# Deeper staging ring for the FFN weight tiles in the first phase: raw-weight buffer, its load semaphores and the load schedule

A Trainium2 kernel in raw Bass, reviewed for correctness before it was run.

## The reference

~~~python
import numpy as np
import jax
import jax.numpy as jnp
def _softmax(x, axis=-1):
    return jax.nn.softmax(x, axis=axis)
def _gelu(x):
    return jax.nn.gelu(x, approximate=True)
def _silu(x):
    return jax.nn.silu(x)
def _sigmoid(x):
    return jax.nn.sigmoid(x)
def _layernorm(x, axis=-1, eps=1e-05):
    m = jnp.mean(x, axis=axis, keepdims=True)
    v = jnp.var(x, axis=axis, keepdims=True)
    return (x - m) / jnp.sqrt(v + eps)
def _scatter_add(tgt, idx, src, axis=0):
    return tgt.at[idx].add(src)
def _segment_sum(src, seg, n):
    return jax.ops.segment_sum(src, seg, n)
kernel_name = 'mk_flamingo_gated_d2_seqx_r8_498774'
def setup_inputs(seed: int=0):
    np.random.seed(seed)
    _w = jnp.asarray
    def _rec_inputs():
        import jax
        import jax.numpy as jnp
        _rk = jax.random.key(seed)
        x = 0.0001212 + 1 * jax.random.normal(jax.random.fold_in(_rk, 1), (8, 128, 512), jnp.float32)
        _lenS = 128 - jax.random.randint(jax.random.fold_in(_rk, 7), (8,), 0, max(1, 128 // 4) + 1, jnp.int32)
        _lenS2 = 128 - jax.random.randint(jax.random.fold_in(_rk, 8), (8,), 0, max(1, 128 // 4) + 1, jnp.int32)
        _ctx_4096P = jax.random.normal(jax.random.fold_in(_rk, 11), (8, 16, 512), jnp.float32)
        _ctx_4096c = jax.random.dirichlet(jax.random.fold_in(_rk, 511), 0.3 * jnp.ones((16,), jnp.float32), (8, 128))
        _ctx_4096t = jnp.einsum('bsk,bkd->bsd', _ctx_4096c, _ctx_4096P)
        _ctx_4096t = _ctx_4096t * jax.lax.rsqrt(jnp.mean(jnp.square(_ctx_4096t)) + 1e-12) * 0.953939
        ctx_4096 = -0.000125008 + 0.999885 * (_ctx_4096t + 0.3 * jax.random.normal(jax.random.fold_in(_rk, 611), (8, 128, 512), jnp.float32))
        _validS = jnp.arange(128)[None, :] < _lenS[:, None]
        _validS2 = jnp.arange(128)[None, :] < _lenS2[:, None]
        _causal = jnp.tril(jnp.ones((128, 128), dtype=bool))
        mask_BxSxS2_ff1 = jnp.where(jnp.ones((8, 128, 128), dtype=bool), 1.0, 0.0).astype(jnp.float32)
        _g = jax.random.normal(jax.random.fold_in(_rk, 9001), (2, 2), jnp.float32)
        _g = jnp.sign(_g) * jnp.maximum(jnp.abs(_g), 1.0) + (_g == 0) * 1.0
        g_xattn = _g[0]
        g_ffn = _g[1]
        return (x, ctx_4096, mask_BxSxS2_ff1, g_xattn, g_ffn)
    x, ctx_4096, mask_BxSxS2_ff1, g_xattn, g_ffn = _rec_inputs()
    def _L0_xattn_setup():
        import jax, jax.numpy as jnp
        import numpy as np
        N, C, S = (16, 64, 512)
        rng = jax.random.key(seed)
        k1, k2, k3 = jax.random.split(rng, 3)
        return {'key': jax.random.normal(k1, (N, C, S), dtype=jnp.float32), 'value': jax.random.normal(k2, (N, C, S), dtype=jnp.float32), 'query': jax.random.normal(k3, (N, C, S), dtype=jnp.float32)}
    _L0_xattn_all = _L0_xattn_setup()
    _L0_xattn_in = {k: v for k, v in _L0_xattn_all.items() if k in ()}
    del _L0_xattn_all
    def _L0_ffn_setup():
        import jax, jax.numpy as jnp
        import numpy as np
        BLOCK = 32
        EMAX = 2
        def _quant_elem(x, mbits):
            emin = 0.0
            max_norm = (2.0 - 2.0 ** (-mbits)) * 2.0 ** EMAX
            ax = jnp.abs(x)
            e = jnp.floor(jnp.log2(jnp.maximum(ax, 2.0 ** (-30))))
            e = jnp.maximum(e, emin)
            step = jnp.exp2(e - mbits)
            q = jnp.round(x / step) * step
            return jnp.clip(q, -max_norm, max_norm)
        def _mx_quant(x, mbits):
            s = x.shape
            xb = x.reshape(s[:-1] + (s[-1] // BLOCK, BLOCK))
            amax = jnp.max(jnp.abs(xb), axis=-1, keepdims=True)
            shared_exp = jnp.floor(jnp.log2(jnp.where(amax > 0, amax, 1.0))) - EMAX
            scale = jnp.exp2(shared_exp)
            q = _quant_elem(xb / scale, mbits) * scale
            return q.reshape(s)
        def _mx_linear(x, w):
            xq = _mx_quant(x, 3)
            wq = _mx_quant(w, 1)
            return jnp.matmul(xq, wq.T)
        key = jax.random.key(seed)
        k1, k2, k3, k4 = jax.random.split(key, 4)
        B, L, H, I = (2, 256, 512, 1376)
        return {'x': jax.random.normal(k1, (B, L, H), dtype=jnp.float32), 'w_gate': jax.random.normal(k2, (I, H), dtype=jnp.float32) * 0.02, 'w_up': jax.random.normal(k3, (I, H), dtype=jnp.float32) * 0.02, 'w_down': jax.random.normal(k4, (H, I), dtype=jnp.float32) * 0.02}
    _L0_ffn_all = _L0_ffn_setup()
    _L0_ffn_in = {k: v for k, v in _L0_ffn_all.items() if k in ('w_gate', 'w_up', 'w_down')}
    del _L0_ffn_all
    def _L1_xattn_setup():
        import jax, jax.numpy as jnp
        import numpy as np
        N_Q_HEADS = 32
        N_KV_HEADS = 8
        D_MODEL = 512
        D_K = 128
        D_V = 128
        ROPE_BASE = 10000.0
        def _rope(x):
            d = x.shape[-1]
            s = x.shape[2]
            inv_freq = 1.0 / ROPE_BASE ** (jnp.arange(0, d, 2, dtype=jnp.float32) / d)
            ang = jnp.arange(s, dtype=jnp.float32)[:, None] * inv_freq[None, :]
            cos = jnp.concatenate([jnp.cos(ang), jnp.cos(ang)], axis=-1)[None, None]
            sin = jnp.concatenate([jnp.sin(ang), jnp.sin(ang)], axis=-1)[None, None]
            x1, x2 = (x[..., :d // 2], x[..., d // 2:])
            rot = jnp.concatenate([-x2, x1], axis=-1)
            return x * cos + rot * sin
        key = jax.random.key(seed)
        ks = jax.random.split(key, 8)
        bs, s = (2, 128)
        inp = {'query': jax.random.normal(ks[0], (bs, s, D_MODEL), dtype=jnp.float32), 'key': jax.random.normal(ks[1], (bs, s, D_MODEL), dtype=jnp.float32), 'value': jax.random.normal(ks[2], (bs, s, D_MODEL), dtype=jnp.float32), 'mask': jnp.ones((bs, s, s), dtype=jnp.float32), 'wq': jax.random.normal(ks[3], (D_MODEL, N_Q_HEADS * D_K), dtype=jnp.float32) * 0.02, 'wk': jax.random.normal(ks[4], (D_MODEL, N_KV_HEADS * D_K), dtype=jnp.float32) * 0.02, 'wv': jax.random.normal(ks[5], (D_MODEL, N_KV_HEADS * D_V), dtype=jnp.float32) * 0.02, 'wo': jax.random.normal(ks[6], (N_Q_HEADS * D_V, D_MODEL), dtype=jnp.float32) * 0.02}
        return inp
    _L1_xattn_all = _L1_xattn_setup()
    _L1_xattn_in = {k: v for k, v in _L1_xattn_all.items() if k in ('wq', 'wk', 'wv', 'wo')}
    del _L1_xattn_all
    def _L1_ffn_setup():
        import jax, jax.numpy as jnp
        import numpy as np
        def sparsemax(z):
            E = z.shape[-1]
            z_sorted = -jnp.sort(-z, axis=-1)
            z_cum = jnp.cumsum(z_sorted, axis=-1)
            k = jnp.arange(1, E + 1, dtype=z.dtype)
            support = 1.0 + k * z_sorted > z_cum
            k_z = jnp.sum(support, axis=-1, keepdims=True)
            tau_sum = jnp.take_along_axis(z_cum, k_z.astype(jnp.int32) - 1, axis=-1)
            tau = (tau_sum - 1.0) / k_z.astype(z.dtype)
            return jnp.maximum(z - tau, 0.0)
        key = jax.random.key(seed)
        ks = jax.random.split(key, 6)
        B, S, D_IN, D_OUT, E, R = (8, 256, 512, 512, 8, 16)
        x = jax.random.normal(ks[0], (B, S, D_IN), dtype=jnp.float32)
        W_base = jax.random.normal(ks[1], (D_OUT, D_IN), dtype=jnp.float32) * D_IN ** (-0.5)
        b_base = jax.random.normal(ks[2], (D_OUT,), dtype=jnp.float32) * 0.01
        W_router = jax.random.normal(ks[3], (E, D_IN), dtype=jnp.float32) * D_IN ** (-0.5)
        b_router = jnp.zeros((E,), dtype=jnp.float32)
        lora_A = jax.random.normal(ks[4], (E, D_IN, R), dtype=jnp.float32) * D_IN ** (-0.5)
        lora_B = jnp.zeros((E, R, D_OUT), dtype=jnp.float32)
        return {'x': x, 'W_base': W_base, 'b_base': b_base, 'W_router': W_router, 'b_router': b_router, 'lora_A': lora_A, 'lora_B': lora_B}
    _L1_ffn_all = _L1_ffn_setup()
    _L1_ffn_in = {k: v for k, v in _L1_ffn_all.items() if k in ('W_base', 'b_base', 'W_router', 'b_router', 'lora_A', 'lora_B')}
    del _L1_ffn_all
    return {'x': x, 'ctx_4096': ctx_4096, 'mask_BxSxS2_ff1': mask_BxSxS2_ff1, 'g_xattn': g_xattn, 'g_ffn': g_ffn, 'L0_ffn_w_gate': _L0_ffn_in['w_gate'], 'L0_ffn_w_up': _L0_ffn_in['w_up'], 'L0_ffn_w_down': _L0_ffn_in['w_down'], 'L1_xattn_wq': _L1_xattn_in['wq'], 'L1_xattn_wk': _L1_xattn_in['wk'], 'L1_xattn_wv': _L1_xattn_in['wv'], 'L1_xattn_wo': _L1_xattn_in['wo'], 'L1_ffn_W_base': _L1_ffn_in['W_base'], 'L1_ffn_b_base': _L1_ffn_in['b_base'], 'L1_ffn_W_router': _L1_ffn_in['W_router'], 'L1_ffn_b_router': _L1_ffn_in['b_router'], 'L1_ffn_lora_A': _L1_ffn_in['lora_A'], 'L1_ffn_lora_B': _L1_ffn_in['lora_B']}
def reference(x, ctx_4096, mask_BxSxS2_ff1, g_xattn, g_ffn, L0_ffn_w_gate, L0_ffn_w_up, L0_ffn_w_down, L1_xattn_wq, L1_xattn_wk, L1_xattn_wv, L1_xattn_wo, L1_ffn_W_base, L1_ffn_b_base, L1_ffn_W_router, L1_ffn_b_router, L1_ffn_lora_A, L1_ffn_lora_B):
    import jax
    import jax.numpy as jnp
    def _L0_xattn_ref(key, value, query):
        import jax, jax.numpy as jnp
        import numpy as np
        N, C, S = (16, 64, 512)
        KC = key.shape[1]
        sim = jnp.einsum('ncs,nds->ncd', key, query) * KC ** (-0.5)
        sim = jax.nn.softmax(sim, axis=1)
        context = jnp.einsum('ncd,nds->ncs', sim, value)
        return context
    def _L0_ffn_ref(x, w_gate, w_up, w_down):
        import jax, jax.numpy as jnp
        import numpy as np
        BLOCK = 32
        EMAX = 2
        def _quant_elem(x, mbits):
            emin = 0.0
            max_norm = (2.0 - 2.0 ** (-mbits)) * 2.0 ** EMAX
            ax = jnp.abs(x)
            e = jnp.floor(jnp.log2(jnp.maximum(ax, 2.0 ** (-30))))
            e = jnp.maximum(e, emin)
            step = jnp.exp2(e - mbits)
            q = jnp.round(x / step) * step
            return jnp.clip(q, -max_norm, max_norm)
        def _mx_quant(x, mbits):
            s = x.shape
            xb = x.reshape(s[:-1] + (s[-1] // BLOCK, BLOCK))
            amax = jnp.max(jnp.abs(xb), axis=-1, keepdims=True)
            shared_exp = jnp.floor(jnp.log2(jnp.where(amax > 0, amax, 1.0))) - EMAX
            scale = jnp.exp2(shared_exp)
            q = _quant_elem(xb / scale, mbits) * scale
            return q.reshape(s)
        def _mx_linear(x, w):
            xq = _mx_quant(x, 3)
            wq = _mx_quant(w, 1)
            return jnp.matmul(xq, wq.T)
        gate = _mx_linear(x, w_gate)
        up = _mx_linear(x, w_up)
        inter = jax.nn.silu(gate) * up
        return _mx_linear(inter, w_down)
    def _L1_xattn_ref(query, key, value, mask, wq, wk, wv, wo):
        import jax, jax.numpy as jnp
        import numpy as np
        N_Q_HEADS = 32
        N_KV_HEADS = 8
        D_MODEL = 512
        D_K = 128
        D_V = 128
        ROPE_BASE = 10000.0
        def _rope(x):
            d = x.shape[-1]
            s = x.shape[2]
            inv_freq = 1.0 / ROPE_BASE ** (jnp.arange(0, d, 2, dtype=jnp.float32) / d)
            ang = jnp.arange(s, dtype=jnp.float32)[:, None] * inv_freq[None, :]
            cos = jnp.concatenate([jnp.cos(ang), jnp.cos(ang)], axis=-1)[None, None]
            sin = jnp.concatenate([jnp.sin(ang), jnp.sin(ang)], axis=-1)[None, None]
            x1, x2 = (x[..., :d // 2], x[..., d // 2:])
            rot = jnp.concatenate([-x2, x1], axis=-1)
            return x * cos + rot * sin
        bs, s, _ = query.shape
        g = N_Q_HEADS // N_KV_HEADS
        q = (query @ wq).reshape(bs, s, N_Q_HEADS, D_K).transpose(0, 2, 1, 3)
        k = (key @ wk).reshape(bs, s, N_KV_HEADS, D_K).transpose(0, 2, 1, 3)
        v = (value @ wv).reshape(bs, s, N_KV_HEADS, D_V).transpose(0, 2, 1, 3)
        q = _rope(q)
        k = _rope(k)
        scale = jnp.sqrt(jnp.float32(D_K))
        qg = q.reshape(bs, N_KV_HEADS, g, s, D_K)
        scores = jnp.einsum('bhgqd,bhkd->bhgqk', qg, k) / scale
        masked = jnp.where(mask[:, None, None].astype(bool), scores, -1000000000.0)
        w = jax.nn.softmax(masked, axis=-1)
        out = jnp.einsum('bhgqk,bhkd->bhgqd', w, v)
        out = out.reshape(bs, N_Q_HEADS, s, D_V).transpose(0, 2, 1, 3).reshape(bs, s, N_Q_HEADS * D_V)
        return out @ wo
    def _L1_ffn_ref(x, W_base, b_base, W_router, b_router, lora_A, lora_B):
        import jax, jax.numpy as jnp
        import numpy as np
        def sparsemax(z):
            E = z.shape[-1]
            z_sorted = -jnp.sort(-z, axis=-1)
            z_cum = jnp.cumsum(z_sorted, axis=-1)
            k = jnp.arange(1, E + 1, dtype=z.dtype)
            support = 1.0 + k * z_sorted > z_cum
            k_z = jnp.sum(support, axis=-1, keepdims=True)
            tau_sum = jnp.take_along_axis(z_cum, k_z.astype(jnp.int32) - 1, axis=-1)
            tau = (tau_sum - 1.0) / k_z.astype(z.dtype)
            return jnp.maximum(z - tau, 0.0)
        base_out = jnp.einsum('bsd,od->bso', x, W_base) + b_base
        logits = jnp.einsum('bsd,ed->bse', x, W_router) + b_router
        weights = sparsemax(logits)
        h = jnp.einsum('bsd,edr->bser', x, lora_A)
        expert_out = jnp.einsum('bser,bse,ero->bso', h, weights, lora_B)
        return base_out + expert_out
    x = x + jnp.tanh(g_xattn[0]) * _L0_xattn_ref(ctx_4096, ctx_4096, _layernorm(x, axis=-1))
    x = x + jnp.tanh(g_ffn[0]) * _L0_ffn_ref(_layernorm(x, axis=-1), L0_ffn_w_gate, L0_ffn_w_up, L0_ffn_w_down)
    x = x + jnp.tanh(g_xattn[1]) * _L1_xattn_ref(_layernorm(x, axis=-1), ctx_4096, ctx_4096, mask_BxSxS2_ff1, L1_xattn_wq, L1_xattn_wk, L1_xattn_wv, L1_xattn_wo)
    x = x + jnp.tanh(g_ffn[1]) * _L1_ffn_ref(_layernorm(x, axis=-1), L1_ffn_W_base, L1_ffn_b_base, L1_ffn_W_router, L1_ffn_b_router, L1_ffn_lora_A, L1_ffn_lora_B)
    return x
_drawn_inputs = setup_inputs
def setup_inputs(seed=0):
    import zlib
    import numpy as np
    out = dict(_drawn_inputs(seed))
    spreads = {'g_ffn': (-1.0, 0.2), 'L1_ffn_b_router': (0.0, 0.29), 'L1_ffn_lora_B': (0.0, 0.1)}
    factors = {'L1_xattn_wq': 3.918, 'L1_xattn_wk': 3.899, 'L1_ffn_b_base': 8.0}
    for name, (base, spread) in spreads.items():
        noise = np.random.default_rng([zlib.crc32(name.encode()), seed]).standard_normal(out[name].shape)
        drawn = base * np.exp(spread * noise) if base else spread * noise
        out[name] = jnp.asarray(drawn.astype(out[name].dtype))
    for name, factor in factors.items():
        out[name] = (out[name] * factor).astype(out[name].dtype)
    return out
~~~

## The kernel before

This version passed the check below.

Parts that the change does not touch are left out, as marked.

~~~python
from contextlib import ExitStack
import concourse.bass as bass
from concourse import mybir
from concourse.alu_op_type import AluOpType as ALU
ACT = mybir.ActivationFunctionType
F32 = mybir.dt.float32
F32R = mybir.dt.float32r
BF16 = mybir.dt.bfloat16
FP8 = mybir.dt.float8e4
I32 = mybir.dt.int32
AX_X = mybir.AxisListType.X
P = 128
B = 8
S = 128
T = B * S
D = 512
C = D // P
HQ, G, DH = 32, 8, 128
R = HQ // G
HALF = T // 2
INTER = 1376
IC = -(-INTER // P)
ILAST = INTER - (IC - 1) * P
BLK = 32
E, RANK = 8, 16
EPS = 1e-5
EXP_BITS = 0x7F800000
TINY = 2.0 ** -100
L0_SCALE = float(S) ** -0.5
L1_SCALE = float(DH) ** -0.5
BIG = 1.5e38
def build(nc, x, ctx_in, mask, g_xattn, g_ffn, w_gate, w_up, w_down, wq, wk, wv, wo,
          W_base, b_base, W_router, b_router, lora_A, lora_B, table, out):
    kt_dram = nc.dram_tensor("kt_scratch", (G, DH, T), F32).ap()
    v_dram = nc.dram_tensor("v_scratch", (B, S, G * DH), F32).ap()
    xf = x
    root = ExitStack()
    with root:
        def sem(name):
            return root.enter_context(nc.semaphore(name))
        def alloc(stack, name, shape, dt):
            return stack.enter_context(nc.sbuf_tensor(name, shape, dt))
        def bank(stack, name, shape, dt):
            return stack.enter_context(nc.psum_tensor(name, shape, dt))
        tab = alloc(root, "tab", [P, 3, P], F32)
        ident, cos_t, sin_t = tab[:, 0, :], tab[:, 1, :], tab[:, 2, :]
        ident16 = alloc(root, "ident16", [P, P], BF16)
        gates = alloc(root, "gates", [P, 4], F32)
        tg = alloc(root, "tg", [P, 4], F32)
        neg_half = alloc(root, "neg_half", [P, 1], F32)
        x_res = alloc(root, "x_res", [P, B, D], F32)
        mask_lim = alloc(root, "mask_lim", [P, B, S], F32)
        xT_hi = alloc(root, "xT_hi", [P, C, T], F32R)
        xT_lo = alloc(root, "xT_lo", [P, C, T], F32R)
        stats = alloc(root, "stats", [P, 2, 6], F32)
        mv = alloc(root, "mv", [P, 2, 2], F32)
        ve = alloc(root, "ve", [P, 2, 2], F32)
        rn = alloc(root, "rn", [P, 2, 2], F32)
        xn = alloc(root, "xn", [P, D], F32)
        s_tab, s_gates, s_mask = sem("s_tab"), sem("s_gates"), sem("s_mask")
        s_x = [sem(f"s_x{b}") for b in range(B)]
        s_ctx = [sem(f"s_ctx{b}") for b in range(B)]
        s_tg, s_const = sem("s_tg"), sem("s_const")
        s_dve = sem("s_dve")
        s_var, s_root, s_rstd, s_applied = sem("s_var"), sem("s_root"), sem("s_rstd"), sem("s_applied")
        def product3(pe, out_ap, lhs, rhs, start=True, stop=True):
            pe.matmul(out_ap, lhs[0], rhs[0], start=start, stop=False)
            pe.matmul(out_ap, lhs[0], rhs[1], start=False, stop=False)
            return pe.matmul(out_ap, lhs[1], rhs[0], start=False, stop=stop)
        def need(eng, s, value):
            if not isinstance(value, int) or value > 0:
                eng.wait_ge(s, value)
        dve_n = [0]
        def mark(ins):
            dve_n[0] += 1
            ins.then_inc(s_dve, 1)
            return dve_n[0]
        def link(dve, ins):
            dve.wait_ge(s_dve, mark(ins))
        def by_chunk(ap):
            return ap.rearrange("p (c s) -> p c s", c=C)
        ln_n = [0, 0, 0]
        ln_slot = [[0, 0], [0, 0]]
        def ln_stats(dve, src, slot=0):
            need(dve, s_rstd, ln_slot[0][slot])
            link(dve, dve.bn_stats(stats[:, slot, :], src))
            link(dve, dve.bn_aggr(mv[:, slot, :], stats[:, slot, :]))
            dve.tensor_scalar(ve[:, slot, 0:1], mv[:, slot, 1:2], EPS, None, ALU.add).then_inc(s_var, 1)
            dve.tensor_scalar(ve[:, slot, 1:2], mv[:, slot, 0:1], -1.0, None, ALU.mult).then_inc(s_var, 1)
            ln_n[0] += 1
            ln_slot[0][slot] = ln_n[0]
        def ln_root(pool, slot=0):
            need(pool, s_applied, ln_slot[1][slot])
            ln_n[1] += 1
            ln_slot[1][slot] = ln_n[1]
            pool.wait_ge(s_var, 2 * ln_n[1])
            pool.tensor_tensor(rn[:, slot, 0:1], ve[:, slot, 0:1], neg_half[:, :], ALU.pow).then_inc(s_root, 1)
            pool.wait_ge(s_root, ln_n[1])
            pool.tensor_tensor(rn[:, slot, 1:2], ve[:, slot, 1:2], rn[:, slot, 0:1], ALU.mult).then_inc(s_rstd, 1)
        def ln_apply(act, src, dst, slot=0):
            ln_n[2] += 1
            act.wait_ge(s_rstd, ln_n[2])
            act.activation(dst, src, ACT.Identity, bias=rn[:, slot, 1:2], scale=rn[:, slot, 0:1]).then_inc(s_applied, 1)
        with ExitStack() as mid:
            wguT = alloc(mid, "wguT", [P, 2, C, INTER], BF16)
            wdT = alloc(mid, "wdT", [P, IC, D], BF16)
            with ExitStack() as st:
                ctx_sb = alloc(st, "ctx_sb", [P, B, D], F32)
                kv_raw = alloc(st, "kv_raw", [P, 2, C, 512], F32)
                kv_hi = alloc(st, "kv_hi", [P, 2, C, 512], F32R)
                kv_lo = alloc(st, "kv_lo", [P, 2, C, 512], F32R)
                xb_hi = alloc(st, "xb_hi", [P, C, P], F32R)
                xb_lo = alloc(st, "xb_lo", [P, C, P], F32R)
                sim_p = alloc(st, "sim_p", [P, P], F32)
                sim_n = alloc(st, "sim_n", [P, P], F32)
                sm = alloc(st, "sm", [P, 4], F32)
                k_swap = alloc(st, "k_swap", [P, HALF], F32)
                k_t1 = alloc(st, "k_t1", [P, HALF], F32)
                k_t2 = alloc(st, "k_t2", [P, HALF], F32)
                k_rot = alloc(st, "k_rot", [P, HALF], F32)
                v_out = alloc(st, "v_out", [P, 512], F32)
                WQ = INTER
                w_raw = alloc(st, "w_raw", [P, 2, WQ], F32)
                w_u = alloc(st, "w_u", [P, 2, WQ], F32)
                w_m = alloc(st, "w_m", [P, WQ], F32)
                w_q = alloc(st, "w_q", [P, 2, WQ], BF16)
                NB = INTER // BLK
                w_amax = alloc(st, "w_amax", [P, NB], F32)
                w_s = alloc(st, "w_s", [P, 3, NB], F32)
                w_rs = alloc(st, "w_rs", [P, 3, NB], F32)
                bk = bank(st, "a_bk", [P, 512], F32)
                bv = bank(st, "a_bv", [P, 512], F32)
                bt = bank(st, "a_bt", [P, 512], F32)
                bs = bank(st, "a_bs", [P, 512], F32)
                bo = bank(st, "a_bo", [P, 512], F32)
                bw = [bank(st, f"a_bw{i}", [P, 1024], BF16) for i in range(2)]
                bc = bank(st, "a_bc", [P, 512], F32)
                s_kvraw = [sem("s_kraw"), sem("s_vraw")]
                s_kvhi, s_kvlo = sem("s_kvhi"), sem("s_kvlo")
                s_ctT, s_cthi, s_ctlo = sem("s_ctT"), sem("s_cthi"), sem("s_ctlo")
                s_kmm, s_kswap, s_kt1, s_kt2, s_krot = (sem(n) for n in ("s_kmm", "s_kswap", "s_kt1", "s_kt2", "s_krot"))
                s_vmm, s_vev = sem("s_vmm"), sem("s_vev")
                s_kst, s_vst = sem("s_kst"), sem("s_vst")
                s_xT, s_xhi, s_xlo = (sem(n) for n in ("s_xT", "s_xhi", "s_xlo"))
                s_sim, s_max, s_exp, s_pn, s_av, s_res = (sem(n) for n in ("s_sim", "s_max", "s_exp", "s_pn", "s_av", "s_res"))
                s_wraw = [sem("s_wraw0"), sem("s_wraw1")]
                s_wsc, s_wu, s_wr, s_wq, s_wT, s_wTc = (sem(n) for n in ("s_wsc", "s_wu", "s_wr", "s_wq", "s_wT", "s_wTc"))
                blk = st.enter_context(nc.Block())
                NT = IC + C
                UNITS = 16
                KV0 = 2
                STEPS = UNITS + KV0
                def by_batch(buf):
                    return buf[:, :].rearrange("p (b s) -> p b s", s=S)
                def over_batches(tab_ap):
                    return tab_ap.unsqueeze(1).broadcast_to([P, B // 2, S])
                def tile_rows(t):
                    return ILAST if t == IC - 1 else P
                def w_view(buf, t, k=None):
                    n = 2 * D if t < IC else INTER
                    return buf[0:tile_rows(t), 0:n].rearrange("p (n k) -> p n k", k=BLK)
                def blocks_of(t):
                    return (2 * D if t < IC else INTER) // BLK
                def scale_view(s_ap, t):
                    return s_ap[0:tile_rows(t), 0:blocks_of(t)].unsqueeze(2).broadcast_to([tile_rows(t), blocks_of(t), BLK])
                @blk.sync
                def _(sp):
                    sp.dma_start(tab[:, :, :], table.rearrange("p (a n) -> p a n", a=3)).then_inc(s_tab, 16)
                    sp.dma_start(gates[:, 0:2], g_xattn.rearrange("(a n) -> a n", a=1).broadcast_to([P, 2])).then_inc(s_gates, 16)
                    sp.dma_start(gates[:, 2:4], g_ffn.rearrange("(a n) -> a n", a=1).broadcast_to([P, 2])).then_inc(s_gates, 16)
                    def load_w(t):
                        if t >= 2:
                            sp.wait_ge(s_wu, t - 1)
                            sp.wait_ge(s_wsc, t - 1)
                        r = tile_rows(t)
                        if t < IC:
                            for j, w in enumerate((w_gate, w_up)):
                                sp.dma_start(w_raw[0:r, t % 2, j * D:(j + 1) * D], w[t * P:t * P + r, :])\
                                  .then_inc(s_wraw[t % 2], 16)
                        else:
                            m = t - IC
                            for j in range(2):
                                h = INTER // 2
                                sp.dma_start(w_raw[:, t % 2, j * h:(j + 1) * h],
                                             w_down[m * P:(m + 1) * P, j * h:(j + 1) * h]).then_inc(s_wraw[t % 2], 16)
                    def load_kv(c):
                        for j, w in enumerate((wk, wv)):
                            if c:
                                sp.wait_ge(s_kvlo, 2 * C)
                            sp.dma_start(kv_raw[:, j, :, :],
                                         w[:, c * 512:(c + 1) * 512].rearrange("(k p) n -> p k n", p=P)).then_inc(s_kvraw[j], 16)
                    load_w(0)
                    sp.dma_start(x_res[:, 0, :], xf[0]).then_inc(s_x[0], 16)
                    for b in range(2):
                        sp.dma_start(ctx_sb[:, b, :], ctx_in[b]).then_inc(s_ctx[b], 16)
                    load_w(1)
                    for b in range(2, 4):
                        sp.dma_start(ctx_sb[:, b, :], ctx_in[b]).then_inc(s_ctx[b], 16)
                    sp.dma_start(x_res[:, 1, :], xf[1]).then_inc(s_x[1], 16)
                    load_kv(0)
                    for b in range(4, B):
                        sp.dma_start(ctx_sb[:, b, :], ctx_in[b]).then_inc(s_ctx[b], 16)
                    for t in range(STEPS):
                        if t + 2 < NT:
                            load_w(t + 2)
                        if t + 2 < B:
                            sp.dma_start(x_res[:, t + 2, :], xf[t + 2]).then_inc(s_x[t + 2], 16)
                        if t == 1:
                            for b in range(B):
                                sp.dma_start(mask_lim[:, b, :], mask[b]).then_inc(s_mask, 16)
                        if t == 5:
                            load_kv(1)
                        u = t - KV0
                        if 0 <= u < UNITS:
                            sp.wait_ge(s_krot, u + 1)
                            g, half = 4 * (u // 8) + (u % 8) // 2, u % 2
                            sp.dma_start(kt_dram[g, :, half * HALF:(half + 1) * HALF], k_rot[:, :]).then_inc(s_kst, 16)
                            sp.wait_ge(s_vev, u + 1)
                            sp.dma_start(v_dram[u % 8, :, (u // 8) * 512:(u // 8 + 1) * 512], v_out[:, :]).then_inc(s_vst, 16)
                    sp.wait_ge(s_kst, 16 * UNITS)
                    sp.wait_ge(s_vst, 16 * UNITS)
                @blk.gpsimd
                def _(pool):
                    pool.memset(neg_half[:, :], -0.5).then_inc(s_const, 1)
                    pool.wait_ge(s_const, 1)
                    def to_units(t):
                        pool.wait_ge(s_wsc, t + 1)
                        need(pool, s_wq, t - 1)
                        pool.tensor_tensor(w_view(w_u[:, t % 2, :], t), w_view(w_raw[:, t % 2, :], t),
                                           scale_view(w_rs[:, t % 3, :], t), ALU.mult).then_inc(s_wu, 1)
                    to_units(0)
                    for t in range(STEPS):
                        if t < B:
                            ln_root(pool)
                        if t + 1 < NT:
                            to_units(t + 1)
                        u = t - KV0
                        if 0 <= u < UNITS:
                            pool.wait_ge(s_kswap, u + 1)
                            need(pool, s_krot, u)
                            pool.tensor_tensor(by_batch(k_t2), by_batch(k_swap), over_batches(sin_t), ALU.mult).then_inc(s_kt2, 1)
                            pool.wait_ge(s_kt2, u + 1)
                            pool.wait_ge(s_kt1, u + 1)
                            need(pool, s_kst, 16 * u)
                            pool.tensor_tensor(k_rot[:, :], k_t1[:, :], k_t2[:, :], ALU.add).then_inc(s_krot, 1)
                        if t < NT:
                            pool.wait_ge(s_wr, t + 1)
                            need(pool, s_wT, t - 1)
                            pool.tensor_tensor(w_view(w_q[:, t % 2, :], t), w_view(w_u[:, t % 2, :], t),
                                               scale_view(w_s[:, t % 3, :], t), ALU.mult).then_inc(s_wq, 1)
                @blk.scalar
                def _(act):
                    act.wait_ge(s_gates, 32)
                    act.activation(tg[:, :], gates[:, :], ACT.Tanh).then_inc(s_tg, 1)
                    act.wait_ge(s_tab, 16)
                    act.activation(ident16[:, :], ident, ACT.Copy).then_inc(s_tg, 1)
                    def split_kv(c):
                        for j in range(2):
                            act.wait_ge(s_kvraw[j], 16 * (c + 1))
                            if c:
                                act.wait_ge(s_kmm if j == 0 else s_vmm, 8)
                            for k in range(C):
                                act.activation(kv_hi[:, j, k, :], kv_raw[:, j, k, :], ACT.Copy).then_inc(s_kvhi, 1)
                    def split_ctx(b):
                        act.wait_ge(s_ctT, b + 1)
                        act.activation(xT_hi[:, :, b * P:(b + 1) * P], by_chunk(bc[:, :]), ACT.Copy).then_inc(s_cthi, 1)
                    for t in range(STEPS):
                        if t < 2:
                            for b in range(4 * t, 4 * t + 4):
                                split_ctx(b)
                        if t < B:
                            need(act, s_xT, t)
                            ln_apply(act, x_res[:, t, :], xn[:, :])
                        if t == 1:
                            split_kv(0)
                        if 0 <= t - 1 < B:
                            b = t - 1
                            act.wait_ge(s_xT, b + 1)
                            need(act, s_sim, b)
                            act.activation(xb_hi[:, :, :], by_chunk(bt[:, :]), ACT.Copy).then_inc(s_xhi, 1)
                        if 0 <= t - 2 < B:
                            b = t - 2
                            act.wait_ge(s_max, b + 1)
                            act.activation(sim_p[:, :], bs[:, 0:P], ACT.Exp, bias=sm[:, 1:2], scale=L0_SCALE,
                                           accum_out=sm[:, 2:3]).then_inc(s_exp, 1)
                        u = t - KV0
                        if 0 <= u < UNITS:
                            act.wait_ge(s_kmm, u + 1)
                            need(act, s_kt2, u)
                            act.activation(k_swap[0:64, :], bk[64:128, :], ACT.Copy)
                            act.activation(k_swap[64:128, :], bk[0:64, :], ACT.Copy).then_inc(s_kswap, 1)
                            act.wait_ge(s_vmm, u + 1)
                            need(act, s_vst, 16 * u)
                            act.activation(v_out[:, :], bv[:, :], ACT.Copy).then_inc(s_vev, 1)
                            if u == 7:
                                split_kv(1)
                        if 0 <= t - 1 < NT:
                            w = t - 1
                            r = tile_rows(w)
                            act.wait_ge(s_wT, w + 1)
                            if w < IC:
                                act.activation(wguT[:, :, :, w * P:w * P + r],
                                               bw[0][:, :].rearrange("p (j c i) -> p j c i", j=2, c=C)[:, :, :, 0:r],
                                               ACT.Copy).then_inc(s_wTc, 1)
                            else:
                                m = w - IC
                                act.activation(wdT[:, 0:8, m * P:(m + 1) * P],
                                               bw[0][:, :].rearrange("p (c i) -> p c i", c=8), ACT.Copy)
                                act.activation(wdT[:, 8:10, m * P:(m + 1) * P],
                                               bw[1][:, 0:256].rearrange("p (c i) -> p c i", c=2), ACT.Copy)
                                act.activation(wdT[0:ILAST, 10, m * P:(m + 1) * P], bw[1][0:ILAST, 256:384],
                                               ACT.Copy).then_inc(s_wTc, 1)
                @blk.vector
                def _(dve):
                    def split_kv_lo(c):
                        for j in range(2):
                            for k in range(C):
                                dve.wait_ge(s_kvhi, 8 * c + 4 * j + k + 1)
                                dve.tensor_tensor(kv_lo[:, j, k, :], kv_raw[:, j, k, :], kv_hi[:, j, k, :].bitcast(F32),
                                                  ALU.subtract).then_inc(s_kvlo, 1)
                    def split_ctx_lo(b):
                        dve.wait_ge(s_cthi, b + 1)
                        toks = slice(b * P, (b + 1) * P)
                        dve.tensor_tensor(xT_lo[:, :, toks], by_chunk(bc[:, :]), xT_hi[:, :, toks].bitcast(F32),
                                          ALU.subtract).then_inc(s_ctlo, 1)
                    amax_at = [0]
                    def block_max(t):
                        r, n = tile_rows(t), blocks_of(t)
                        dve.wait_ge(s_wraw[t % 2], 32 * (t // 2 + 1))
                        need(dve, s_wsc, t)
                        amax_at[0] = mark(dve.tensor_reduce(w_amax[0:r, 0:n], w_view(w_raw[:, t % 2, :], t), AX_X, ALU.max,
                                                            apply_absolute_value=True))
                    def exponents(t):
                        r, n = tile_rows(t), blocks_of(t)
                        dve.wait_ge(s_dve, amax_at[0])
                        need(dve, s_wq, t - 2)
                        return mark(dve.tensor_scalar(w_s[0:r, t % 3, 0:n].bitcast(I32), w_amax[0:r, 0:n].bitcast(I32),
                                                      EXP_BITS, None, ALU.bitwise_and))
                    def scale(t, at):
                        e = w_s[0:tile_rows(t), t % 3, 0:blocks_of(t)]
                        dve.wait_ge(s_dve, at)
                        return mark(dve.tensor_scalar(e, e, TINY, 0.25, ALU.max, ALU.mult))
                    def inverse_scale(t, at):
                        r, n = tile_rows(t), blocks_of(t)
                        dve.wait_ge(s_dve, at)
                        dve.reciprocal(w_rs[0:r, t % 3, 0:n], w_s[0:r, t % 3, 0:n]).then_inc(s_wsc, 1)
                    def weights(t):
                        r, n = tile_rows(t), blocks_of(t) * BLK
                        u, m = w_u[0:r, t % 2, 0:n], w_m[0:r, 0:n]
                        dve.wait_ge(s_wu, t + 1)
                        need(dve, s_dve, rounded_at[0])
                        a = mark(dve.tensor_scalar(m.bitcast(I32), u.bitcast(I32), EXP_BITS, None, ALU.bitwise_and))
                        if t + 2 < NT:
                            block_max(t + 2)
                        dve.wait_ge(s_dve, a)
                        a = mark(dve.tensor_scalar(m, m, 1.0, 1.5 * 2.0 ** 22, ALU.max, ALU.mult))
                        return a
                    def weights_add(t, a):
                        r, n = tile_rows(t), blocks_of(t) * BLK
                        u, m = w_u[0:r, t % 2, 0:n], w_m[0:r, 0:n]
                        dve.wait_ge(s_dve, a)
                        return mark(dve.tensor_tensor(u, u, m, ALU.add))
                    def weights_sub(t, a):
                        r, n = tile_rows(t), blocks_of(t) * BLK
                        u, m = w_u[0:r, t % 2, 0:n], w_m[0:r, 0:n]
                        dve.wait_ge(s_dve, a)
                        rounded_at[0] = mark(dve.tensor_tensor(u, u, m, ALU.subtract))
                        return rounded_at[0]
                    def weights_clip(t, a):
                        r, n = tile_rows(t), blocks_of(t) * BLK
                        u = w_u[0:r, t % 2, 0:n]
                        dve.wait_ge(s_dve, a)
                        dve.tensor_scalar(u, u, 6.0, -6.0, ALU.min, ALU.max).then_inc(s_wr, 1)
                    rounded_at = [0]
                    for t in (0, 1):
                        block_max(t)
                        inverse_scale(t, scale(t, exponents(t)))
                    for t in range(STEPS):
                        b2, b3, u = t - 2, t - 3, t - KV0
                        if t < B:
                            dve.wait_ge(s_x[t], 16)
                            ln_stats(dve, x_res[:, t, :])
                        if t < NT:
                            a = weights(t)
                        if t < 2:
                            for b in range(4 * t, 4 * t + 4):
                                split_ctx_lo(b)
                        if t == 1:
                            split_kv_lo(0)
                        if 0 <= b2 < B:
                            dve.wait_ge(s_sim, b2 + 1)
                            c = mark(dve.tensor_reduce(sm[:, 0:1], bs[:, 0:P], AX_X, ALU.max))
                        if t < NT:
                            a = weights_add(t, a)
                        if 0 <= b2 < B:
                            dve.wait_ge(s_dve, c)
                            dve.tensor_scalar(sm[:, 1:2], sm[:, 0:1], -L0_SCALE, None, ALU.mult).then_inc(s_max, 1)
                        if t + 2 < NT:
                            e = exponents(t + 2)
                        if 0 <= b3 < B:
                            dve.wait_ge(s_av, b3 + 1)
                            dve.wait_ge(s_tg, 1)
                            dve.scalar_tensor_tensor(x_res[:, b3, :], bo[:, :], tg[:, 0:1], x_res[:, b3, :],
                                                     ALU.mult, ALU.add).then_inc(s_res, 1)
                        if t < NT:
                            a = weights_sub(t, a)
                        if t + 2 < NT:
                            e = scale(t + 2, e)
                        if 0 <= b2 < B:
                            dve.wait_ge(s_exp, b2 + 1)
                            c = mark(dve.reciprocal(sm[:, 3:4], sm[:, 2:3]))
                        if t < NT:
                            weights_clip(t, a)
                        if 0 <= b2 < B:
                            dve.wait_ge(s_dve, c)
                            need(dve, s_av, b2)
                            dve.tensor_scalar(sim_n[:, :], sim_p[:, :], sm[:, 3:4], None, ALU.mult).then_inc(s_pn, 1)
                        if t + 2 < NT:
                            inverse_scale(t + 2, e)
                        if 0 <= t - 1 < B:
                            dve.wait_ge(s_xhi, t)
                            dve.tensor_tensor(xb_lo[:, :, :], by_chunk(bt[:, :]), xb_hi[:, :, :].bitcast(F32),
                                              ALU.subtract).then_inc(s_xlo, 1)
                        if 0 <= u < UNITS:
                            dve.wait_ge(s_kswap, u + 1)
                            need(dve, s_krot, u)
                            dve.tensor_tensor(by_batch(k_t1), by_batch(bk), over_batches(cos_t), ALU.mult).then_inc(s_kt1, 1)
                            if u == 7:
                                split_kv_lo(1)
                        if t == 3:
                            dve.wait_ge(s_mask, 16 * B)
                            link(dve, dve.tensor_scalar(mask_lim[:, :, :], mask_lim[:, :, :], 0.0, None, ALU.not_equal))
                            dve.tensor_scalar(mask_lim[:, :, :], mask_lim[:, :, :], 0.5, 2.0 * BIG, ALU.subtract, ALU.mult)
                @blk.tensor
                def _(pe):
                    pe.wait_ge(s_tab, 16)
                    for t in range(STEPS):
                        u, b1, b2 = t - KV0, t - 1, t - 2
                        if t < 2:
                            for b in range(4 * t, 4 * t + 4):
                                pe.wait_ge(s_ctx[b], 16)
                                need(pe, s_ctlo, b)
                                for c in range(C):
                                    last = pe.transpose(bc[:, c * P:(c + 1) * P], ctx_sb[:, b, c * P:(c + 1) * P], ident)
# ... lines 445 to 474 left out
                        if 0 <= b1 < B:
# ... lines 476 to 482 left out
                            last.then_inc(s_sim, 1)
                        if t < NT:
                            r = tile_rows(t)
                            pe.wait_ge(s_wq, t + 1)
# ... lines 487 to 499 left out
            with ExitStack() as st:
                NBX = D // BLK
                NBI = INTER // BLK
# ... lines 503 to 520 left out
                NTL = [(0, 512), (512, 512), (1024, INTER - 1024)]
# ... lines 522 to 528 left out
                def input_norms(b):
                    return B + b + 1 + max(b - 2, 0)
                def output_norms(b):
                    return B + min(b + 3, B) + b + 1
# ... lines 533 to 572 left out
                def _(dve):
                    def exponent_scale(sc):
                        link(dve, dve.tensor_scalar(sc[:, 1, :].bitcast(I32), sc[:, 0, :].bitcast(I32), EXP_BITS, None,
                                                    ALU.bitwise_and))
                        link(dve, dve.tensor_scalar(sc[:, 1, :], sc[:, 1, :], TINY, 16.0, ALU.max, ALU.mult))
                        return dve.reciprocal(sc[:, 2, :], sc[:, 1, :])
                    def input_max(b):
                        dve.wait_ge(s_applied, input_norms(b))
                        need(dve, s_xq, b)
                        return mark(dve.tensor_reduce(xs[:, 0, :], to_blocks(xn[:, :]), AX_X, ALU.max, apply_absolute_value=True))
                    def input_scale(a):
                        dve.wait_ge(s_dve, a)
                        exponent_scale(xs).then_inc(s_xsc, 1)
                    def input_round(b):
                        dve.wait_ge(s_xw, b + 1)
                        need(dve, s_xq, b)
                        dve.tensor_scalar(x_8[:, :], x_w[:, :], 7.5 / 64, -7.5 / 64, ALU.min, ALU.max,
                                          saturate=False).then_inc(s_x8, 1)
                    def gate_up(s, i):
# ... lines 592 to 596 left out
                    def inner_round(b):
                        dve.wait_ge(s_iw, b + 1)
                        need(dve, s_iq, b)
                        dve.tensor_scalar(i_8[:, :], i_w[:, :], 7.5 / 64, -7.5 / 64, ALU.min, ALU.max,
                                          saturate=False).then_inc(s_i8, 1)
                    ln_stats(dve, x_res[:, 0, :], 0)
                    input_scale(input_max(0))
                    input_round(0)
                    for s in range(B + 2):
# ... lines 606 to 617 left out
                        if s < B:
                            gate_up(s, 2)
                            dve.wait_ge(s_mul, 3 * s + 3)
                            need(dve, s_iq, s)
                            link(dve, dve.tensor_reduce(is_[:, 0, :], to_blocks(inter[:, :]), AX_X, ALU.max,
                                                        apply_absolute_value=True))
                            exponent_scale(is_).then_inc(s_isc, 1)
# ... lines 625 to 723 left out
        with ExitStack() as st:
            WIN = 16
            NWIN = G * B // WIN
# ... lines 727 to 882 left out
            def _(dve):
# ... lines 884 to 901 left out
                def mask_and_max(n, par, b):
# ... lines 903 to 906 left out
                    dve.wait_ge(s_msk, n + 1)
                    dve.tensor_reduce(nmax[:, 0, :], sc_m[:, :, :], AX_X, ALU.max).then_inc(s_mx0, 1)
                    dve.wait_ge(s_mx0, n + 1)
                    dve.tensor_scalar(nmax[:, 1, :], nmax[:, 0, :], -L1_SCALE, None, ALU.mult).then_inc(s_mx, 1)
# ... lines 911 to 1021 left out
        with ExitStack() as st:
            ER = E * RANK
            NRT = E + ER
# ... lines 1025 to 1150 left out
            def _(dve):
# ... lines 1152 to 1158 left out
                for s in range(B + 1):
# ... lines 1160 to 1173 left out
                    if s < B:
                        dve.wait_ge(s_lg, s + 1)
                        zl, zs, zc, kz, sup, on = (z[:, i, :] for i in range(6))
                        link(dve, dve.tensor_tensor(zl, b_r[:, 0:E], bias_r[:, :], ALU.add))
                        link(dve, dve.max(zs, zl))
                        link(dve, dve.tensor_tensor_scan(zc, one8[:, :], zs, 0.0, ALU.mult, ALU.add))
                        link(dve, dve.tensor_tensor(kz, zs, kvec[:, :], ALU.mult))
                        link(dve, dve.scalar_tensor_tensor(sup, kz, 1.0, zc, ALU.add, ALU.is_gt))
                        link(dve, dve.tensor_reduce(sc1[:, 0:1], sup, AX_X, ALU.add))
                        link(dve, dve.scalar_tensor_tensor(on, kvec[:, :], sc1[:, 0:1], zc, ALU.is_equal, ALU.mult))
                        link(dve, dve.tensor_reduce(sc1[:, 1:2], on, AX_X, ALU.add))
                        link(dve, dve.reciprocal(sc1[:, 2:3], sc1[:, 0:1]))
                        link(dve, dve.tensor_scalar(sc1[:, 3:4], sc1[:, 1:2], 1.0, sc1[:, 2:3], ALU.subtract, ALU.mult))
                        link(dve, dve.tensor_scalar(z[:, 7, :], zl, sc1[:, 3:4], 0.0, ALU.subtract, ALU.max))
                        if s:
                            dve.wait_ge(s_hT, s)
                        dve.tensor_tensor(hw[:, :, :], b_r[:, E:NRT].rearrange("p (e r) -> p e r", e=E),
                                          z[:, 7, :].unsqueeze(2).broadcast_to([P, E, RANK]), ALU.mult).then_inc(s_hw, 1)
_INS = ['x', 'ctx_4096', 'mask_BxSxS2_ff1', 'g_xattn', 'g_ffn', 'L0_ffn_w_gate', 'L0_ffn_w_up', 'L0_ffn_w_down',
# ... lines 1193 to 1200 left out
def kernel(**inputs):
# ... lines 1202 to 1211 left out
    for key, a in arrays.items():
        args.append(nc.dram_tensor(key, a.shape, _mybir.dt.from_np(a.dtype), kind="ExternalInput").ap())
    args.append(nc.dram_tensor("out_0_dram", (B, S, D), F32, kind="ExternalOutput").ap())
# ... lines 1215 to 1218 left out
~~~

## The change

The first phase streams 15 tiles of `w_gate`/`w_up` and `w_down` through `w_raw`, quantises them and transposes them into `wguT` and `wdT`. The change gives `w_raw` three slots instead of two, with one load semaphore per slot. Three tiles are loaded before the loop, and each step then loads tile t+3 instead of t+2. The aim is to have each tile's data in SBUF one step earlier, so that the block maximum on the Vector engine does not wait for the DMA.

~~~diff
--- before.py
+++ after.py
@@ -119,9 +119,9 @@
                 k_t2 = alloc(st, "k_t2", [P, HALF], F32)
                 k_rot = alloc(st, "k_rot", [P, HALF], F32)
                 v_out = alloc(st, "v_out", [P, 512], F32)
                 WQ = INTER
-                w_raw = alloc(st, "w_raw", [P, 2, WQ], F32)
+                w_raw = alloc(st, "w_raw", [P, 3, WQ], F32)
                 w_u = alloc(st, "w_u", [P, 2, WQ], F32)
                 w_m = alloc(st, "w_m", [P, WQ], F32)
                 w_q = alloc(st, "w_q", [P, 2, WQ], BF16)
                 NB = INTER // BLK
@@ -142,9 +142,9 @@
                 s_vmm, s_vev = sem("s_vmm"), sem("s_vev")
                 s_kst, s_vst = sem("s_kst"), sem("s_vst")
                 s_xT, s_xhi, s_xlo = (sem(n) for n in ("s_xT", "s_xhi", "s_xlo"))
                 s_sim, s_max, s_exp, s_pn, s_av, s_res = (sem(n) for n in ("s_sim", "s_max", "s_exp", "s_pn", "s_av", "s_res"))
-                s_wraw = [sem("s_wraw0"), sem("s_wraw1")]
+                s_wraw = [sem(f"s_wraw{i}") for i in range(3)]
                 s_wsc, s_wu, s_wr, s_wq, s_wT, s_wTc = (sem(n) for n in ("s_wsc", "s_wu", "s_wr", "s_wq", "s_wT", "s_wTc"))
                 blk = st.enter_context(nc.Block())
                 NT = IC + C
                 UNITS = 16
@@ -168,22 +168,21 @@
                     sp.dma_start(tab[:, :, :], table.rearrange("p (a n) -> p a n", a=3)).then_inc(s_tab, 16)
                     sp.dma_start(gates[:, 0:2], g_xattn.rearrange("(a n) -> a n", a=1).broadcast_to([P, 2])).then_inc(s_gates, 16)
                     sp.dma_start(gates[:, 2:4], g_ffn.rearrange("(a n) -> a n", a=1).broadcast_to([P, 2])).then_inc(s_gates, 16)
                     def load_w(t):
-                        if t >= 2:
-                            sp.wait_ge(s_wu, t - 1)
-                            sp.wait_ge(s_wsc, t - 1)
+                        need(sp, s_wu, t - 2)
+                        need(sp, s_wsc, t - 2)
                         r = tile_rows(t)
                         if t < IC:
                             for j, w in enumerate((w_gate, w_up)):
-                                sp.dma_start(w_raw[0:r, t % 2, j * D:(j + 1) * D], w[t * P:t * P + r, :])\
-                                  .then_inc(s_wraw[t % 2], 16)
+                                sp.dma_start(w_raw[0:r, t % 3, j * D:(j + 1) * D], w[t * P:t * P + r, :])\
+                                  .then_inc(s_wraw[t % 3], 16)
                         else:
                             m = t - IC
                             for j in range(2):
                                 h = INTER // 2
-                                sp.dma_start(w_raw[:, t % 2, j * h:(j + 1) * h],
-                                             w_down[m * P:(m + 1) * P, j * h:(j + 1) * h]).then_inc(s_wraw[t % 2], 16)
+                                sp.dma_start(w_raw[:, t % 3, j * h:(j + 1) * h],
+                                             w_down[m * P:(m + 1) * P, j * h:(j + 1) * h]).then_inc(s_wraw[t % 3], 16)
                     def load_kv(c):
                         for j, w in enumerate((wk, wv)):
                             if c:
                                 sp.wait_ge(s_kvlo, 2 * C)
@@ -193,17 +192,18 @@
                     sp.dma_start(x_res[:, 0, :], xf[0]).then_inc(s_x[0], 16)
                     for b in range(2):
                         sp.dma_start(ctx_sb[:, b, :], ctx_in[b]).then_inc(s_ctx[b], 16)
                     load_w(1)
+                    load_w(2)
                     for b in range(2, 4):
                         sp.dma_start(ctx_sb[:, b, :], ctx_in[b]).then_inc(s_ctx[b], 16)
                     sp.dma_start(x_res[:, 1, :], xf[1]).then_inc(s_x[1], 16)
                     load_kv(0)
                     for b in range(4, B):
                         sp.dma_start(ctx_sb[:, b, :], ctx_in[b]).then_inc(s_ctx[b], 16)
                     for t in range(STEPS):
-                        if t + 2 < NT:
-                            load_w(t + 2)
+                        if t + 3 < NT:
+                            load_w(t + 3)
                         if t + 2 < B:
                             sp.dma_start(x_res[:, t + 2, :], xf[t + 2]).then_inc(s_x[t + 2], 16)
                         if t == 1:
                             for b in range(B):
@@ -225,9 +225,9 @@
                     pool.wait_ge(s_const, 1)
                     def to_units(t):
                         pool.wait_ge(s_wsc, t + 1)
                         need(pool, s_wq, t - 1)
-                        pool.tensor_tensor(w_view(w_u[:, t % 2, :], t), w_view(w_raw[:, t % 2, :], t),
+                        pool.tensor_tensor(w_view(w_u[:, t % 2, :], t), w_view(w_raw[:, t % 3, :], t),
                                            scale_view(w_rs[:, t % 3, :], t), ALU.mult).then_inc(s_wu, 1)
                     to_units(0)
                     for t in range(STEPS):
                         if t < B:
@@ -325,11 +325,11 @@
                                           ALU.subtract).then_inc(s_ctlo, 1)
                     amax_at = [0]
                     def block_max(t):
                         r, n = tile_rows(t), blocks_of(t)
-                        dve.wait_ge(s_wraw[t % 2], 32 * (t // 2 + 1))
+                        dve.wait_ge(s_wraw[t % 3], 32 * (t // 3 + 1))
                         need(dve, s_wsc, t)
-                        amax_at[0] = mark(dve.tensor_reduce(w_amax[0:r, 0:n], w_view(w_raw[:, t % 2, :], t), AX_X, ALU.max,
+                        amax_at[0] = mark(dve.tensor_reduce(w_amax[0:r, 0:n], w_view(w_raw[:, t % 3, :], t), AX_X, ALU.max,
                                                             apply_absolute_value=True))
                     def exponents(t):
                         r, n = tile_rows(t), blocks_of(t)
                         dve.wait_ge(s_dve, amax_at[0])
~~~

## The check

The check is the build for the chip, then a run in the instruction-level simulator with its race detector on. The run must end, and the outputs must be finite and agree with the reference within bounds. The ways it can end:

A. it passes
B. a data race: two accesses to the same memory (SBUF, PSUM or DRAM) that nothing orders, a PSUM bank conflict among them
C. a semaphore race: a wait that different increments can meet, or an increment or clear that is not ordered with a wait and can change what the wait sees
D. deadlock or hang: instructions wait on each other for ever, whether the build finds the cycle, the simulator stops, or the run times out
E. NaN or inf turns up in an output or on the way
F. wrong values: finite, but they differ from the reference by more than the check allows
G. a read of memory that was never written or still holds another tile's data, or an access out of bounds
H. the build refuses the kernel: no space, an operand or instruction that the hardware rules do not allow, or a check of the builder such as low-precision accumulation
I. the chip stops the program with an error

## The review, before the run

**SBUF space (the place to trust least).** `w_raw` grows from 11008 to 16512 bytes per partition. The peak, with small tensors rounded up to 32 bytes, is:
- Root tensors: 57344, mostly `x_res` 16384, `xT_hi`/`xT_lo` 32768, `mask_lim` 4096, `xn` 2048 and `tab` 1536.
- `wguT` 22016 and `wdT` 11264, which brings the sum to 90624.
- `ctx_sb`, `kv_raw`, `kv_hi` and `kv_lo`: 65536. `xb_*`: 4096. `sim_*` and `sm`: 1056. The four `k_*` buffers and `v_out`: 10240.
- `w_raw` 16512, `w_u` 11008, `w_m` 5504, `w_q` 5504, and `w_amax`/`w_s`/`w_rs` about 1280.

The total is about 211360 bytes, or 206.4 KiB. The Trainium skill's SBUF page gives 224 KiB active less 16 KiB of descriptor scratch, so about 208 KiB. About 1.6 KB remains, which is tight but fits. The later phases allocate after this stack closes, so their peaks do not change.

**Slot reuse, DMA against readers.** `load_w(t)` overwrites the slot of tile t-3. That slot has two readers, `block_max(t-3)` on Vector and `to_units(t-3)` on Pool.
- `need(sp, s_wu, t - 2)` requires t-2 increments, that is tiles 0 to t-3 multiplied.
- `need(sp, s_wsc, t - 2)` requires `inverse_scale(t-3)`, which follows `block_max(t-3)` through `s_dve`.
- For t = 0, 1, 2 the value is at most 0 and no wait is emitted, which is right for the first use of each slot.
- For t = 3 both waits ask for 1.

**Load semaphores.** Each tile adds 2×16 to `s_wraw[t % 3]`. Tile t is number t//3+1 in its slot, and `block_max` waits for `32 * (t // 3 + 1)`. For t = 14 this is slot 2 and 160, and tiles 2, 5, 8, 11 and 14 give 5×32 = 160. The next load on a slot is issued only after `s_wu` shows its previous tile consumed, and that comes after the previous wait on that semaphore. Increments of two tiles therefore never mix. The two DMAs of one tile share a semaphore, but only their full sum is awaited.

**Pool's read of fresh data.** `to_units` has no wait on `s_wraw`. Its `pool.wait_ge(s_wsc, t + 1)` comes after the Vector wait on the load, so the order is transitive, as before.

**Index consistency.** All four uses of `w_raw` (two loads, `to_units`, `block_max`) now use `t % 3`. `w_u` and `w_q` keep `t % 2`, and `w_s`/`w_rs` keep their existing `t % 3`. Their guards are not touched.

**Deadlock.** At step t SP used to wait for `s_wu` and `s_wsc` at t+1 to load tile t+2. It now waits for the same values to load tile t+3. `to_units(t)` is issued before Pool's step t, so the wait is met without anything SP has yet to send in that step. Tile n's load now stands after the K/V stores of unit n-6 instead of n-5, which is a weaker condition. The early `load_w(2)` has no wait.

**Tail.** `if t + 3 < NT` runs t = 0 to 11 and loads tiles 3 to 14. With the three preloads, all 15 tiles are loaded exactly once. Step 12 loses its wait, but the remaining stores have their own waits on `s_krot` and `s_vev`.

**Other SP transfers.** `x_res`, `ctx_sb` and `mask_lim` are first writes with their own semaphores. `load_kv(1)` is still guarded by `s_kvlo`. None of them relied on the moved weight waits.

**Shapes and uninitialised reads.** Tile 10 loads and reads 96 rows of 1024 columns. Tiles 11 to 14 load two halves of 688 columns and read 1376. Nothing unwritten is read.

**Numerics and PSUM.** The arithmetic, the bank use and the matmul flags are unchanged.

**Semaphore count.** One more is allocated. The first phase and the root together hold about 60. The later phases' names are not shown, but a limit passed by exactly one is unlikely.

Chances: A 94%, B 1%, C 1%, D 1%, E 0.3%, F 0.5%, G 0.4%, H 1.6%, I 0.2%.

Forecast: A.

## The result

The version passed the check.

## Which parts matter

Each of these was run through the same check:

- the change without its part at lines 146 to 174 (from `s_wraw = [sem("s_wraw0"), sem("s_wraw1")]`) of the kernel before: was refused by the build ("IndexError: list index out of range /   line 1216, in kernel: build(nc, *args) /   line 166, in build: @blk.sync")
- the change without its part at lines 178 to 179 (from `sp.dma_start(w_raw[0:r, t % 2, j * D:(j + 1) * D], w[t * P:t * P + r, `) of the kernel before: failed with a data race ("RaceCondition: Single-core race (core 0) / WRITE(w_raw) without proper synchronization with prior op WRITE(w_raw) that updates s_wraw0 to 16, but this WRITE only waited on s_wraw0 >= 0. Both are SDMA packets (numbered per (queue, engine) ring, over the whole run, in the order their producers registered them): prior is packets on HWDGE queue of SP (qSPDynamicHW) engines 0,1,2,3,4,5,6,7,8,9,10,11,12,13,14,15 (#3 on engine 0); current is packets on HWDGE queue of SP (qSPDynamicHW) engines 0,1,2,3,4,5,6,7,8,9,10,11,12,13,14,15 (#10 on engine 0): same ring (e")
- the change without its part at lines 184 to 197 (from `sp.dma_start(w_raw[:, t % 2, j * h:(j + 1) * h],`) of the kernel before: deadlocked ("DeadlockException: Deadlock detected! / simulate(): machine quiescent with 22 timeline(s) still parked — deadlock: /   core 0 I-1291: parked on DeviceAcquire { device: Engine { engine: PE, component: WAIT_STAGE }, role: OTHER, parts: DeviceParts { mask: 65535, mode: 0 } }")

## Why

The arithmetic is unchanged; only the ring of raw weight tiles moved. The version holds because slot, semaphore, awaited count and load schedule all moved to depth three together, and the reuse waits match that depth.

**Slot reuse.** `load_w(t)` writes slot `t % 3`, last used by tile t-3. Its readers are `block_max(t-3)` on Vector and `to_units(t-3)` on Pool. `need(sp, s_wu, t - 2)` covers the Pool read. `need(sp, s_wsc, t - 2)` covers the Vector read, because `inverse_scale` follows `block_max` through `s_dve`. For tiles 0, 1 and 2 no wait is emitted, and each of those is the first use of its slot.

The second run shows what happens when a slot does not match that wait. With the `w_gate`/`w_up` loads left on `t % 2`, tile 2 goes to slot 0 with no wait while tile 0 may still be landing. The tool reports two writes of `w_raw`, the later one having "only waited on s_wraw0 >= 0". Its numbers fit. Counting SP's DMAs from zero gives `tab` 0, `gates` 1 and 2, tile 0 at 3 and 4, `x_res` 5, `ctx_sb` 6 and 7, tile 1 at 8 and 9, and tile 2 at 10. The message names #3 and #10.

**One semaphore per slot.** Each tile adds 32 to `s_wraw[t % 3]`, and tile t is use t//3+1 of its slot, so `32 * (t // 3 + 1)` is exact. Tile 14 waits for 160, the sum of tiles 2, 5, 8, 11 and 14. The first run kept two semaphores (and, in the same part, the old reuse waits) and failed in the build with "list index out of range", so that slip cannot reach the simulator.

A count left at `t // 2 + 1` would ask for 64 on slot 2 for tile 2, which had received only 32 (not run).

**Coverage of the tiles.** Three preloads and `if t + 3 < NT` (t = 0 to 11) load tiles 0 to 14 once each. The third run removed the preload `load_w(2)` and put the `w_down` loads back on `t % 2`; it deadlocked. By reading, the missing preload is enough:
- Vector, in its trip 0, calls `block_max(2)` inside `weights(0)` and waits for slot 2's semaphore to reach 32.
- The first load left that raises this semaphore is tile 5, in SP's trip 2. It waits for `s_wu` at 3.
- The third increment of `s_wu` is `to_units(2)`, in Pool's trip 1. Pool is held in trip 0 at `pool.wait_ge(s_wr, t + 1)`.
- That increment of `s_wr` is `weights_clip(0)`, which stands after `block_max(2)` in Vector's trip 0.

**Progress of the full change.** In trip t SP waits for `s_wu` and `s_wsc` at t+1, the same values as before, but loads tile t+3 instead of t+2. The ring is deeper without a stronger wait.

**Space.** The review's sum, about 211360 bytes of about 208 KiB per partition, is consistent with the build accepting the kernel.

**Not settled.** The tool text printed for the deadlock names only a parked PE instruction, so the chain above is a reading. That run mixed two edits and, on that reading, stopped long before tile 11, so it does not test the `w_down` slots. The reuse waits, the index edits in `to_units` and `block_max`, the enlarged allocation and the `t + 3` schedule were not left out alone. Nothing shown gives a time.

## On a chip

The pass does not show that the deeper ring is faster, and no chip run is shown. As for ordering, the code waits for the full 32 per tile on a semaphore of its own slot; the Trainium skill's page "DMA: Bandwidth & Descriptors" says that only the full count means the data has landed and asks for one semaphore per slot in flight, so no new ordering risk is visible there.

## The review in hindsight

The review was right. The deciding step was to follow slot reuse and the load count together: tile t takes the slot of tile t-3, both readers are covered by waits at t-2, and "For t = 14 this is slot 2 and 160". The second run confirms that a slot out of step with those waits is a race.

The sentence "With the three preloads, all 15 tiles are loaded exactly once" was the other load-bearing check. The third run, which lost the preload of tile 2, deadlocked as that count would suggest.

The SBUF sum was named as the place deserving the least trust. It was worked out in numbers, fitted by about 1.6 KB, and the build accepted it. No real flaw stands out.

## What to carry to other kernels

When a ring gets deeper, list everything that depends on its depth: the slot index at every use, the semaphore list, the distance in the reuse waits, the awaited count per slot, the preloads and the first tile loaded in the loop. Move them together; here, the three parts left out in the runs gave a build error, a data race and a deadlock. Count that the preloads and the loop load every tile exactly once, and work out the peak of SBUF with the larger buffer.
